# A change to a kernel

A Trainium2 kernel in raw Bass. Each change is traced through the code before it is run; then its result is given, and at the end why.

## The inputs

The reference program's inputs, by name, type and shape:

~~~text
x: float32 [32, 256, 512]
ctx_512: float32 [32, 256, 256]
L0_xattn_Wq: float32 [512, 512]
L0_xattn_bq: float32 [512]
L0_xattn_Wk: float32 [256, 512]
L0_xattn_bk: float32 [512]
L0_xattn_Wv: float32 [256, 512]
L0_xattn_bv: float32 [512]
L0_xattn_gamma: float32 [512]
L0_xattn_beta: float32 [512]
L1_xattn_Wq: float32 [512, 512]
L1_xattn_bq: float32 [512]
L1_xattn_Wk: float32 [256, 512]
L1_xattn_bk: float32 [512]
L1_xattn_Wv: float32 [256, 512]
L1_xattn_bv: float32 [512]
L1_xattn_Wo: float32 [512, 512]
L1_xattn_bo: float32 [512]
~~~

## The kernel

This version passes the check below. Parts that the changes do not touch are left out, as marked.

~~~python
from contextlib import ExitStack
import concourse.bass as bass
from concourse import mybir
F32 = mybir.dt.float32
F32R = mybir.dt.float32r
ALU = mybir.AluOpType
ACT = mybir.ActivationFunctionType
AX_X = mybir.AxisListType.X
P = 128
BANKS = 8
LOWEST = -3.4028235e38
EPS = 1e-6
# ... lines 13 to 17 left out
          + [("pr", 2), ("pc", 0), ("pr", 3), ("pc", 1)] + tiles("out", 4))
PREP0 = tiles("wqT0", 4) + tiles("wkT0", 2) + tiles("wqk0", 2) + tiles("u0", 1)
# ... lines 20 to 33 left out
BANK = place_banks()
def front_only(order):
    return [t for t in order if t[0] in FRONT]
def insert_after(order, tile, extra):
    at = order.index(tile) + 1
# ... lines 39 to 43 left out
class Iteration:
    def __init__(self, pairs, known, j=None):
        self.pairs, self.known, self.j = pairs, known, j
        self.front = j is not None or known < pairs
        self.back = j is not None or known > 0
        self.parity = known % 2
    def times(self, per, plus):
        return self.known * per + plus if self.j is None else self.j * (2 * per) + (self.known * per + plus)
# ... lines 52 to 63 left out
def two_cross_attentions(nc, x, ctx, wq0, bq0, wk0, bk0, wv0, bv0, gamma, beta,
                         wq1, bq1, wk1, bk1, wv1, bv1, wo1, bo1, out):
    S, T, D = x.shape
    M, C = ctx.shape[1:]
    PAIRS = S // 2
    KD, KC = D // P, C // P
    J = 2 * T // P
# ... lines 71 to 76 left out
    with ExitStack() as whole:
        def sb(name, shape, dt=F32, scope=whole):
            return scope.enter_context(nc.sbuf_tensor(name, shape, dt))
        def pair(name, shape, scope=whole):
            return sb(name + "_hi", shape, F32R, scope), sb(name + "_lo", shape, F32R, scope)
        def sem(name):
            return whole.enter_context(nc.semaphore(name))
        psum = [whole.enter_context(nc.psum_tensor(f"bank{b}", [P, 512], F32)) for b in range(BANKS)]
        ident = sb("ident", [P, P])
        ones_r = sb("ones_r", [P, P], F32R)
        WQK = [pair("wqk0", [P, KD, C]), pair("wqk1", [P, KD, C])]
        WV0 = pair("wv0", [P, KC, D])
        WVO = pair("wvo", [P, KC, D])
# ... lines 90 to 96 stand in the diff
        gscale = sb("gscale", [P, KD])
        XN = [sb("x_even", [P, J, D]), sb("x_odd", [P, J, D])]
        ctxn = sb("ctxn", [P, J, C])
        XT = pair("xT", [P, KD, J * P])
# ... lines 101 to 107 stand in the diff
        RB = sb("rb", [P, J * P])
        mx0, neg0, sum0, rinv0 = (sb(n, [P, J]) for n in ("mx0", "neg0", "sum0", "rinv0"))
        r1, mx1, top1, neg1, sum1, rinv1 = (sb(n, [P, J]) for n in ("r1", "mx1", "top1", "neg1", "sum1", "rinv1"))
        stats = sb("stats", [P, J, 6])
# ... lines 112 to 116 left out
        CT_even, CN_even = pair("cT_even", [P, KC, J * P]), pair("cn_even", [P, J, C])
        with ExitStack() as stage0:
            wq0_sb = sb("wq0_sb", [P, KD, D], scope=stage0)
            wk0_sb = sb("wk0_sb", [P, KC, D], scope=stage0)
# ... lines 121 to 128 stand in the diff
        CT, CN = [CT_even, CT_odd], [CN_even, CN_odd]
        with ExitStack() as stage1:
            wq1_sb = sb("wq1_sb", [P, KD, D], scope=stage1)
            wqT1 = sb("wqT1", [P, KD, D], scope=stage1)
            wk1_sb = sb("wk1_sb", [P, KC, D], scope=stage1)
            wkT1 = sb("wkT1", [P, KD, C], scope=stage1)
            wv1_sb = sb("wv1_sb", [P, KC, D], scope=stage1)
            wvT1 = sb("wvT1", [P, KD, C], scope=stage1)
            wo1_sb = sb("wo1_sb", [P, KD, D], scope=stage1)
            bo1_b = sb("bo1_b", [P, D], scope=stage1)
# ... lines 139 to 141 left out
            bk1_b = sb("bk1_b", [P, D], scope=stage1)
            betaq = sb("betaq", [P, KD], scope=stage1)
            dots = [sb(f"dots{n}", [P, KD + KC + 1], scope=stage1) for n in range(2)]
# ... lines 145 to 150 left out
        filled = [sem(f"filled{b}") for b in range(BANKS)]
        emptied = [sem(f"emptied{b}") for b in range(BANKS)]
        x_loaded = [sem("x_even_loaded"), sem("x_odd_loaded")]
        ctx_loaded = sem("ctx_loaded")
        ROWS = 4
        rows_in_or_stored = sem("rows_in_or_stored")
        wq0_loaded = [sem(f"wq0_block{k}_loaded") for k in range(KD)]
        loaded = {n: sem(f"{n}_loaded") for n in
                  ("wk0", "wv0", "rows0", "rows1", "cols", "wq1", "wk1", "wv1", "wo1")}
        ident_ready, consts_ready, zeroed = sem("ident_ready"), sem("consts_ready"), sem("zeroed")
        wv0_hi, wv0_ready, gscale_ready = sem("wv0_rounded"), sem("wv0_ready"), sem("gscale_ready")
        dots_ready, u_ready, c_ready = sem("dots_ready"), sem("u_ready"), sem("c_ready")
        beta_ready = sem("beta_ready")
        prep_hi = sem("prep_hi")
        hi = {n: sem(f"{n}_hi_ready") for n in ("xT", "cT", "cn", "y", "w", "wc", "nT", "y1", "pt", "pc")}
# ... lines 166 to 173 stand in the diff
        mx1_ready, top1_ready, neg1_ready, rinv1_ready = (sem("mx1_ready"), sem("top1_ready"),
                                                          sem("neg1_ready"), sem("rinv1_ready"))
        scaled_ready, resid_ready = sem("scaled_ready"), sem("resid_ready")
        block = whole.enter_context(nc.Block())
        def at(tile):
            return psum[BANK[tile]]
        def wait_filled(eng, it, name, k=0):
            eng.wait_ge(filled[BANK[name, k]], it.fill((name, k)))
        def wait_emptied(eng, it, name, k=0):
            eng.wait_ge(emptied[BANK[name, k]], it.fill((name, k)))
# ... lines 184 to 191 left out
        def _(sp):
# ... lines 193 to 202 left out
            sp.dma_start(wk0_sb[:], wk0.rearrange("(k p) e -> p k e", p=P)).then_inc(loaded["wk0"], 16)
            for t, v in ((bq0_b, bq0), (bk0_b, bk0)):
                sp.dma_start(t[:], v.partition_broadcast(P)).then_inc(loaded["rows0"], 16)
            sp.dma_start(XN[0][:], rows_of(x_rows, 0)).then_inc(x_loaded[0], 16)
            sp.dma_start(ctxn[:], rows_of(ctx_rows, 0)).then_inc(ctx_loaded, 16)
            sp.dma_start(wv0_sb[:], wv0.rearrange("(k p) e -> p k e", p=P)).then_inc(loaded["wv0"], 16)
            for t, v in ((bv0_b, bv0), (gamma_b, gamma), (beta_b, beta), (bo1_b, bo1)):
                sp.dma_start(t[:], v.partition_broadcast(P)).then_inc(rows_in_or_stored, 16)
            sp.dma_start(wq1_sb[:], wq1.rearrange("(k p) e -> p k e", p=P)).then_inc(loaded["wq1"], 16)
            for t, v in ((bq1_b, bq1), (bk1_b, bk1)):
                sp.dma_start(t[:], v.partition_broadcast(P)).then_inc(loaded["rows1"], 16)
            with nc.allow_non_contiguous_dma("two vectors, one element per partition"):
                for t, v in ((gamma_col, gamma), (bv1_col, bv1)):
                    sp.dma_start(t[:], by_partition(v)).then_inc(loaded["cols"], 16)
            sp.dma_start(wk1_sb[:], wk1.rearrange("(k p) e -> p k e", p=P)).then_inc(loaded["wk1"], 16)
            sp.dma_start(wv1_sb[:], wv1.rearrange("(k p) e -> p k e", p=P)).then_inc(loaded["wv1"], 16)
            sp.dma_start(wo1_sb[:], wo1.rearrange("(k p) e -> p k e", p=P)).then_inc(loaded["wo1"], 16)
            def iteration(it):
# ... lines 221 to 229 left out
                if more:
                    if it.back:
                        sp.wait_ge(n_ready, n_made)
                    sp.dma_start(XN[1 - it.parity][:], rows_of(x_rows, upcoming))\
                        .then_inc(x_loaded[1 - it.parity], 16)
                    sp.wait_ge(filled[BANK["cT", KC - 1]], cT_filled)
                    sp.wait_ge(cn_lo, cn_cut)
                    sp.dma_start(ctxn[:], rows_of(ctx_rows, upcoming)).then_inc(ctx_loaded, 16)
                if it.back:
                    for j in range(J):
                        sp.wait_ge(emptied[BANK["out", j]], out_made[j])
                    sp.dma_start(rows_of(out_rows, finished), R[:]).then_inc(rows_in_or_stored, 16)
            run(sp, iteration)
            sp.wait_ge(rows_in_or_stored, 16 * (ROWS + PAIRS))
        @block.tensor
        def _(pe):
            def begin(it, name, k=0):
                n = it.fill((name, k))
                if it.j is not None or n > 1:
                    pe.wait_ge(emptied[BANK[name, k]], n - 1)
                return at((name, k))
            def end(mm, name, k=0):
                mm.then_inc(filled[BANK[name, k]], 1)
            def passes(w, m):
                return ((w[0], m[0]), (w[0], m[1]), (w[1], m[0]))
            def product(dst, terms, last=True, first=True):
                for n, (w, m) in enumerate(terms):
                    mm = pe.matmul(dst, w, m, start=first and n == 0, stop=last and n == len(terms) - 1)
                return mm
            def transposes(it, name, k, blocks):
                dst = begin(it, name, k)
                for n, src in enumerate(blocks):
# ... lines 262 to 278 stand in the diff
                pe.wait_ge(arrived, 16)
                for g in range(2):
# ... lines 281 to 288 stand in the diff
                    pe.wait_ge(wq0_loaded[k], 16)
                    for e in range(KD):
                        mm = pe.transpose(at(("wqT0", e))[:, k * P:(k + 1) * P], wq0_sb[:, k, e * P:(e + 1) * P],
                                          ident[:])
                        if k == KD - 1:
                            end(mm, "wqT0", e)
                transpose_kv(it, "wkT0", wk0_sb, loaded["wk0"])
                weight_products(it, 0, wqT0, wkT0)
                pe.wait_ge(u_ready, 1)
                spread(it, "u0", terms[0])
            def prepare1a(it):
                pe.wait_ge(loaded["wq1"], 16)
                for e in range(KD):
                    transposes(it, "wqT1", e, [wq1_sb[:, k, e * P:(e + 1) * P] for k in range(KD)])
                transpose_kv(it, "wkT1", wk1_sb, loaded["wk1"])
# ... lines 304 to 310 stand in the diff
            def prepare1c(it):
                for g in range(2):
                    wait_emptied(pe, it, "wvT1", g)
                pe.wait_ge(loaded["wo1"], 16)
                pe.wait_ge(loaded["cols"], 16 * 2)
                for c in range(KC):
                    dst = begin(it, "wvo", c)
                    end(product(dst[:, :D], [(wvT1[:, h, c * P:(c + 1) * P], wo1_sb[:, h, :])
                                             for h in range(KD)]), "wvo", c)
                dst = begin(it, "bo1")
                end(product(dst[:, :D], [(bv1_col[:, h:h + 1].to_broadcast([P, P]), wo1_sb[:, h, :])
                                         for h in range(KD)]), "bo1")
            def transpose_inputs(it):
                xn = XN[it.parity]
                pe.wait_ge(x_loaded[it.parity], it.loads())
                for k in range(KD):
                    transposes(it, "xT", k, [xn[:, j, k * P:(k + 1) * P] for j in range(J)])
                pe.wait_ge(ctx_loaded, it.times(16, 16))
                for c in range(KC):
                    transposes(it, "cT", c, [ctxn[:, j, c * P:(c + 1) * P] for j in range(J)])
            def transpose_n(it):
                pe.wait_ge(n_ready, it.times(J, 0))
                for k in range(KD):
                    transposes(it, "nT", k, [N[:, j, k * P:(k + 1) * P] for j in range(J)])
            def project(it, name, source, wqk, src):
                dst = [begin(it, name, c) for c in range(KC)]
                for k in range(KD):
                    wait_emptied(pe, it, source, k)
                    for c in range(KC):
                        w = [h[:, k, c * P:(c + 1) * P] for h in wqk]
                        mm = product(dst[c][:], passes(w, [h[:, k, :] for h in src]),
# ... lines 342 to 344 left out
            def spread_r0(it):
                pe.wait_ge(r0s_ready, it.times(1, 1))
                spread(it, "rb", r0s)
            def scores0(it):
# ... lines 349 to 353 left out
                for b in range(2):
                    dst = begin(it, "s0", b)
                    for mt in range(RM):
                        m0 = b * M + mt * P
                        part = dst[:, mt * T:(mt + 1) * T]
                        terms = []
# ... lines 360 to 362 left out
                        mm = product(part, terms)
                    end(mm, "s0", b)
            def scores1(it):
# ... lines 366 to 368 left out
                for b in range(2):
                    dst = begin(it, "s1", b)
                    for tt in range(RT):
                        t0 = b * T + tt * P
                        terms = []
# ... lines 374 to 376 left out
                        mm = product(dst[:, tt * M:(tt + 1) * M], terms)
                    end(mm, "s1", b)
            def weigh(it, name, b, cn, probs):
                dst = begin(it, name, b)
                for ct in range(KC):
                    terms = []
# ... lines 383 to 385 left out
                    mm = product(dst[:, ct * T:(ct + 1) * T], terms)
                end(mm, name, b)
            def weigh0(it, b):
                pe.wait_ge(w_lo, it.times(2 * RM, (b + 1) * RM))
                if b == 0:
                    pe.wait_ge(cn_lo, it.times(1, 1))
                weigh(it, "wc", b, CN[it.parity], W)
            def row_sums(it):
                dst = begin(it, "rs")
                end(product(dst[:], [(ones_r[:], h[:, :, mt, :]) for mt in range(RM) for h in W]), "rs")
# ... lines 396 to 398 left out
            def apply(it, name, source, j, left, right):
                b, tt = divmod(j, RT)
                if tt == 0:
                    wait_emptied(pe, it, source, b)
                dst = begin(it, name, j)
# ... lines 404 to 413 stand in the diff
                if begin_it:
                    prepare0(it)
                if it.front:
                    transpose_inputs(it)
                    project(it, "y", "xT", WQK[0], XT)
                if begin_it:
                    prepare1a(it)
                if it.back:
# ... lines 422 to 427 left out
                if it.back:
                    project(it, "y1", "nT", WQK[1], NT)
                if it.front:
                    weigh0(it, 0)
                    weigh0(it, 1)
                    row_sums(it)
                if it.back:
                    scores1(it)
# ... lines 436 to 442 stand in the diff
                    transpose_probs(it, 0)
                    transpose_probs(it, 1)
                for b in range(2):
                    if it.front:
                        apply(it, "pr", "wc", 2 + b, WC, WV0)
                    if it.back:
                        wait_emptied(pe, it, "pt", b)
                        weigh(it, "pc", b, CN[1 - it.parity], PT)
                if begin_it:
# ... lines 452 to 459 left out
        def _(act):
# ... lines 461 to 469 left out
            def prep_copy(it, name, k, dst, scale=1.0):
                wait_filled(act, it, name, k)
                src = at((name, k))[:, 0:dst.free_size()] if len(dst.shape) == 2 else at((name, k))[:]
                act.activation(dst, src, ACT.Copy, scale=scale).then_inc(emptied[BANK[name, k]], 1)
            def two(t, g):
                return t[:, 2 * g:2 * g + 2, :].rearrange("p k c -> p (k c)")
            def round_weights(it, L, k, scale):
                g, h = divmod(k, 2)
                wait_filled(act, it, f"wqk{L}", g)
# ... lines 479 to 488 stand in the diff
            def prepare1a(it):
                for e in range(KD):
                    prep_copy(it, "wqT1", e, wqT1[:, e, :])
                for g in range(2):
                    prep_copy(it, "wkT1", g, two(wkT1, g))
            def prepare1b(it):
                for g in range(2):
                    prep_copy(it, "wvT1", g, two(wvT1, g))
                act.wait_ge(gscale_ready, 1)
                for k in range(KD):
                    round_weights(it, 1, k, gscale[:, k:k + 1])
                prep_copy(it, "u1", 0, u_b[1][:])
# ... lines 501 to 514 stand in the diff
            def softmax0(it):
                for b in range(2):
                    act.wait_ge(neg0_ready, it.times(2, b + 1))
                    for mt in range(RM):
# ... lines 519 to 522 left out
                for b in range(2):
                    act.wait_ge(rinv0_ready, it.times(2, b + 1))
                    for mt in range(RM):
                        q = b * RM + mt
                        act.activation(W[0][:, b, mt, :], E0[:, b, mt, :], ACT.Copy,
                                       scale=rinv0[:, q:q + 1]).then_inc(hi["w"], 1)
            def softmax1(it):
                for b in range(2):
                    act.wait_ge(neg1_ready, it.times(2, b - 1))
                    for tt in range(RT):
                        q = b * RT + tt
# ... lines 534 to 539 stand in the diff
                    act.activation(prod[j % 2][:], prod[j % 2][:], ACT.Copy,
                                   accum_out=r1[:, j:j + 1]).then_inc(r1_ready, 1)
            def halves(t, b):
                return t[:, b].rearrange("p k t -> p (k t)")
            def iteration(it):
                begin_it = it.j is None and it.known == 0
                if begin_it:
                    prepare0(it)
                if it.front:
                    for k in range(KD):
                        round_bank(it, "xT", k, XT[0][:, k, :])
                    for c in range(KC):
# ... lines 552 to 557 stand in the diff
                    prepare1a(it)
                if it.back:
                    for k in range(KD):
                        round_bank(it, "nT", k, NT[0][:, k, :])
                if it.front:
                    prep_copy(it, "rb", 0, RB[:])
                if it.back:
                    row_terms(it, (0, 1))
# ... lines 566 to 572 stand in the diff
                    for c in range(KC):
                        round_bank(it, "y1", c, Y1[0][:, c, :], bias=ccol[1][:, c:c + 1])
# ... lines 575 to 586 stand in the diff
                        round_bank(it, "pc", b, halves(PC[0], b))
            run(act, iteration)
        @block.vector
        def _(dve):
            rounded = {"prep": 0, "dots": 0}
            def low(it, name, k, dst, high, bias=None, scale=None, per=0, back=0):
                dve.wait_ge(hi[name], it.times(per, k + 1 - back * per))
                src = at((name, k))[:]
# ... lines 595 to 598 left out
                i.then_inc(emptied[BANK[name, k]], 1)
            def low_weights(it, name, k, parts, bank_parts, scales):
# ... lines 601 to 604 left out
                i.then_inc(emptied[BANK[name, k]], 1)
# ... lines 606 to 611 left out
            def dot(dst, a, b):
                n = rounded["dots"]
                rounded["dots"] += 1
                if n >= J:
                    dve.wait_ge(dots_ready, n - J + 1)
                i = dve.tensor_tensor_reduce(N[:, n % J, :], a, b, 1.0, 0.0, ALU.mult, ALU.add, dst)
                i.then_inc(dots_ready, 1)
            def dots_done():
                dve.wait_ge(dots_ready, rounded["dots"])
            def wq_bk(L, wq, bk):
                for k in range(KD):
                    dot(dots[L][:, k:k + 1], wq[:, k, :], bk[:])
            def wk_bq(L, wk, bq, bk):
                for c in range(KC):
                    dot(dots[L][:, KD + c:KD + c + 1], wk[:, c, :], bq[:])
                dot(dots[L][:, KD + KC:], bk[:], bq[:])
# ... lines 628 to 633 stand in the diff
                for k in range(KD):
                    dve.wait_ge(wq0_loaded[k], 16)
                wq_bk(0, wq0_sb, bk0_b)
                dots_done()
                dve.tensor_scalar(terms[0][:, :KD], dots[0][:, :KD], SCALE, None, ALU.mult).then_inc(u_ready, 1)
                low_wqk(it, 0, lambda k: SCALE)
# ... lines 640 to 661 stand in the diff
                    wait_emptied(dve, it, "wqT1", e)
                    dot(betaq[:, e:e + 1], wqT1[:, e, :], beta_b[:])
                dots_done()
            def prepare1b(it):
                low_wqk(it, 1, lambda k: gscale[:, k:k + 1])
                wait_filled(dve, it, "q1")
                dve.tensor_tensor(bq1_b[:], at(("q1", 0))[:], bq1_b[:], ALU.add).then_inc(emptied[BANK["q1", 0]], 1)
            def column_terms1(it):
                wait_emptied(dve, it, "q1")
                dve.wait_ge(loaded["wk1"], 16)
                wk_bq(1, wk1_sb, bq1_b, bk1_b)
            def prepare1c(it):
# ... lines 674 to 676 left out
                dve.wait_ge(rows_in_or_stored, 16 * ROWS)
                dve.tensor_tensor(bo1_b[:], at(("bo1", 0))[:, 0:D], bo1_b[:], ALU.add)\
                   .then_inc(emptied[BANK["bo1", 0]], 1)
                wait_emptied(dve, it, "bo1")
                dve.tensor_tensor(beta_b[:], beta_b[:], bo1_b[:], ALU.add).then_inc(beta_ready, 1)
            def row_terms0(it):
                dve.wait_ge(x_loaded[it.parity], it.loads())
                if it.j is None and it.known == 0:
                    wait_emptied(dve, it, "u0")
                for j in range(J):
                    if it.j is not None or it.known or j:
                        dve.wait_ge(r0_ready, it.times(J, j))
                    dve.tensor_tensor_reduce(RB[:], XN[it.parity][:, j, :], u_b[0][:], 1.0, 0.0, ALU.mult,
                                             ALU.add, r0[:, j:j + 1]).then_inc(r0_ready, 1)
                dve.wait_ge(r0_ready, it.times(J, J))
                dve.tensor_scalar(r0s[:], r0[:], ccol[0][:, KC:KC + 1], None, ALU.add).then_inc(r0s_ready, 1)
            def maxima0(it):
                for b in range(2):
# ... lines 695 to 698 left out
                    for mt in range(RM):
# ... lines 700 to 703 left out
                        i.then_inc(*((emptied[BANK["s0", b]], 1) if mt == RM - 1 else (mx0_ready, 1)))
                    dve.wait_ge(mx0_ready, it.times(2, b + 1))
                    wait_emptied(dve, it, "s0", b)
                    q = slice(b * RM, (b + 1) * RM)
                    dve.tensor_scalar(neg0[:, q], mx0[:, q], -1.0, None, ALU.mult).then_inc(neg0_ready, 1)
            def maxima1(it):
                s = ccol[1][:, KC:KC + 1]
                dve.wait_ge(r1_ready, it.times(J, 0))
                for b in range(2):
# ... lines 713 to 716 left out
                    dve.wait_ge(mx1_ready, it.times(2, b - 1))
                    dve.scalar_tensor_tensor(top1[:, q], r1[:, q], s, mx1[:, q], ALU.add, ALU.add)\
                       .then_inc(top1_ready, 1)
                    dve.wait_ge(top1_ready, it.times(2, b - 1))
                    dve.scalar_tensor_tensor(neg1[:, q], r1[:, q], s, top1[:, q], ALU.add, ALU.subtract)\
                       .then_inc(neg1_ready, 1)
            def normalise0(it):
                for b in range(2):
                    dve.wait_ge(exp0_ready, it.times(2, b + 1))
                    q = slice(b * RM, (b + 1) * RM)
                    dve.reciprocal(rinv0[:, q], sum0[:, q]).then_inc(rinv0_ready, 1)
                for b in range(2):
                    for mt in range(RM):
                        q = b * RM + mt
                        dve.wait_ge(hi["w"], it.times(2 * RM, q + 1))
                        dve.scalar_tensor_tensor(W[1][:, b, mt, :], E0[:, b, mt, :], rinv0[:, q:q + 1],
                                                 W[0][:, b, mt, :].bitcast(F32), ALU.mult, ALU.subtract)\
                           .then_inc(w_lo, 1)
            def norm_and_output(it):
# ... lines 736 to 741 stand in the diff
                    wait_emptied(dve, it, "pr", j)
                    dve.bn_stats(stats[:, j, :], xn[:, j, :]).then_inc(stats_ready, 1)
                def aggregate(b):
                    for j in range(b * RT, (b + 1) * RT):
                        dve.bn_aggr(mv[:, j, :], stats[:, j, :]).then_inc(mv_ready, 1)
                    dve.wait_ge(mv_ready, it.times(J, (b + 1) * RT))
                    q = slice(b * RT, (b + 1) * RT)
                    dve.tensor_scalar(var_eps[:, q], mv[:, q, 1], EPS, None, ALU.add).then_inc(var_ready, 1)
                def normalise(j):
                    dve.wait_ge(rstd_ready, it.times(2, j // RT + 1))
                    dve.tensor_scalar(N[:, j, :], xn[:, j, :], mv[:, j, 0:1], rstd[:, j:j + 1], ALU.subtract,
                                      ALU.mult).then_inc(n_ready, 1)
                def output(j):
                    wait_filled(dve, it, "out", j)
                    dve.wait_ge(resid_ready, it.times(J, j + 1 - J))
                    dve.scalar_tensor_tensor(R[:, j, :], at(("out", j))[:], rinv1[:, j:j + 1], R[:, j, :],
                                             ALU.mult, ALU.add).then_inc(emptied[BANK["out", j]], 1)
# ... lines 759 to 772 left out
                if it.front:
                    dve.wait_ge(stats_ready, it.times(J, RT))
# ... lines 775 to 779 left out
                if it.front:
                    if it.back:
                        wait_filled(dve, it, "nT", KD - 1)
                        dve.wait_ge(scaled_ready, it.times(J, 0))
# ... lines 784 to 787 left out
                if it.back:
                    cut_pc(1)
                    dve.wait_ge(rinv1_ready, it.times(1, 0))
                    output(0)
                if it.front:
                    dve.wait_ge(stats_ready, it.times(J, J))
# ... lines 794 to 807 left out
            def iteration(it):
                begin_it = it.j is None and it.known == 0
                if begin_it:
                    prepare0(it)
                if it.front:
                    for k in range(KD):
                        low(it, "xT", k, XT[1][:, k, :], XT[0][:, k, :], per=KD)
                    for c in range(KC):
                        low(it, "cT", c, CT[it.parity][1][:, c, :], CT[it.parity][0][:, c, :], per=KC)
                    row_terms0(it)
                    for c in range(KC):
# ... lines 819 to 824 stand in the diff
                if it.front:
                    maxima0(it)
                if begin_it:
                    beta_wq1(it)
# ... lines 829 to 835 stand in the diff
                        low(it, "y1", c, Y1[1][:, c, :], Y1[0][:, c, :], bias=ccol[1][:, c:c + 1], per=KC, back=1)
# ... lines 837 to 846 stand in the diff
                    maxima1(it)
                norm_and_output(it)
                if begin_it:
                    prepare1c(it)
            run(dve, iteration)
        @block.gpsimd
        def _(pool):
            pool.memset(ones_r[:].bitcast(F32), 1.0).then_inc(consts_ready, 1)
            pool.memset(ident[:], 0.0).then_inc(ident_ready, 1)
# ... lines 856 to 862 stand in the diff
                pool.wait_ge(hi["cn"], it.times(1, 1))
                pool.tensor_tensor(CN[it.parity][1][:], ctxn[:], CN[it.parity][0][:].bitcast(F32), ALU.subtract)\
                    .then_inc(cn_lo, 1)
            def rstds(it):
                for b in range(2):
                    pool.wait_ge(var_ready, it.times(2, b + 1))
                    q = slice(b * RT, (b + 1) * RT)
                    pool.tensor_tensor(rstd[:, q], var_eps[:, q], minus_half[:, q], ALU.pow).then_inc(rstd_ready, 1)
            def row_products(it):
                for j in range(J):
                    pool.wait_ge(n_ready, it.times(J, j + 1 - J))
# ... lines 874 to 883 stand in the diff
            def iteration(it):
                if it.front:
# ... lines 886 to 892 stand in the diff
                if it.j is None and it.known == 0:
                    iteration(it)
                    wait_emptied(pool, it, "u1")
# ... lines 896 to 902 left out
def kernel(**inputs):
# ... lines 904 to 909 left out
    for name in _INS:
        a = _np.ascontiguousarray(inputs[name])
        arrays[f"in_{name}_dram"] = a
        args.append(nc.dram_tensor(f"in_{name}_dram", a.shape, _mybir.dt.from_np(a.dtype), kind="ExternalInput").ap())
    args.append(nc.dram_tensor("out_0_dram", inputs['x'].shape, _mybir.dt.float32, kind="ExternalOutput").ap())
# ... lines 915 to 917 left out
~~~

## The check

Each version is built for the chip and then run in the instruction-level simulator with its race detector on. The run must end, and the outputs must be finite and agree with the reference within bounds. A version can fail by a data race, a semaphore race, a deadlock, NaN or inf, wrong values, a read of memory that it has not written, or a refusal by the build. The simulator fills memory that was never written with NaN and refuses most reads of bytes that still belong to an earlier tile. The race detector takes semaphore waits and drains, with what follows from them, as order. Queue order serves between TensorE's matmuls and transposes, except in the row-tile case below; on another engine it does not order a compute instruction's write after an earlier compute instruction's read, whatever the distance. It also counts as data races, when nothing orders them, two engines on one PSUM bank and 32-partition quadrant, reads included; two matmuls from different row tiles of one tiling mode into one bank and quadrant; and two Pool instructions in which different Q7 cores both read or both write the same 16 partitions, the cores being counted from each operand's start partition. A wait on an engine's compute instruction covers its earlier compute instructions. Most reads of SBUF or PSUM bytes last written under another tensor's name are refused, padding included.

## Change 1, to the kernel above

~~~diff
--- before.py
+++ after.py
@@ -90,7 +90,7 @@
         terms = [sb("terms0", [P, KD + KC + 1]), sb("terms1", [P, KD + KC + 1])]
         ccol = [t[:, KD:KD + KC + 1] for t in terms]
         u_b = [sb("u0_b", [P, D]), sb("u1_b", [P, D])]
-        bv0_rows = sb("bv0_rows", [P, D], F32R)
+        bv0_b = sb("bv0_b", [P, D])
         gamma_b = sb("gamma_b", [P, D])
         beta_b = sb("beta_b", [P, D])
         gamma_col, bv1_col = sb("gamma_col", [P, KD]), sb("bv1_col", [P, KD])
@@ -101,7 +101,8 @@
         Y = pair("y", [P, KC, J * P])
         E0 = sb("e0", [P, 2, RM, T])
         N = sb("n", [P, J, D])
-        RS = sb("rs", [P, J * P], F32R)
+        diag = sb("diag", [P, J * P])
+        rs = sb("rs", [P, J])
         prod = [sb("prod0", [P, D]), sb("prod1", [P, D])]
         r0 = sb("r0", [P, J])
         r0s = sb("r0s", [P, J])
@@ -121,8 +122,6 @@
             wv0_sb = sb("wv0_sb", [P, KC, D], scope=stage0)
             wqT0 = sb("wqT0", [P, KD, D], scope=stage0)
             wkT0 = sb("wkT0", [P, KD, C], scope=stage0)
-            bv0_b = sb("bv0_b", [P, D], scope=stage0)
-            bv0_hi = sb("bv0_hi", [P, D], F32R, scope=stage0)
         CT_odd, CN_odd = pair("cT_odd", [P, KC, J * P]), pair("cn_odd", [P, J, C])
         W = pair("w", [P, 2, RM, T])
         WC = pair("wc", [P, 2, KC, T])
@@ -166,8 +165,7 @@
         cn_lo, w_lo = sem("cn_lo_ready"), sem("w_lo_ready")
         r0_ready, r0s_ready, exp0_ready = sem("r0_ready"), sem("r0s_ready"), sem("exp0_ready")
         mx0_ready, neg0_ready, rinv0_ready = sem("mx0_ready"), sem("neg0_ready"), sem("rinv0_ready")
-        bv0_rounded, bv0_zeroed, bv0_ready = sem("bv0_rounded"), sem("bv0_zeroed"), sem("bv0_ready")
-        rs_hi_ready = sem("rs_hi_ready")
+        bias_ready, x_biased = sem("bias_ready"), sem("x_biased")
         stats_ready, mv_ready = sem("stats_ready"), sem("mv_ready")
         var_ready, rstd_ready, n_ready = sem("var_ready"), sem("rstd_ready"), sem("n_ready")
         prod_ready, r1_ready = sem("prod_ready"), sem("r1_ready")
@@ -262,17 +260,18 @@
                     mm = pe.transpose(dst[:, n * P:(n + 1) * P], src, ident[:])
                 end(mm, name, k)
             def weight_products(it, L, wqT, wkT):
-                for h in range(KD):
-                    wait_emptied(pe, it, f"wqT{L}", h)
-                for h in range(KC):
-                    wait_emptied(pe, it, f"wkT{L}", h)
-                for g in range(KD // 2):
-                    dst = begin(it, f"wqk{L}", g)
-                    for h in range(2):
-                        k = 2 * g + h
-                        mm = product(dst[:, h * C:(h + 1) * C],
-                                     [(wqT[:, e, k * P:(k + 1) * P], wkT[:, e, :]) for e in range(KD)])
-                    end(mm, f"wqk{L}", g)
+                for k in range(KD):
+                    g, h = divmod(k, 2)
+                    if h == 0:
+                        dst = begin(it, f"wqk{L}", g)
+                    for e in range(KD):
+                        if k == 0:
+                            wait_emptied(pe, it, f"wqT{L}", e)
+                            wait_emptied(pe, it, f"wkT{L}", e // 2)
+                        mm = pe.matmul(dst[:, h * C:(h + 1) * C], wqT[:, e, k * P:(k + 1) * P], wkT[:, e, :],
+                                       start=e == 0, stop=e == KD - 1)
+                    if h == 1:
+                        end(mm, f"wqk{L}", g)
             def spread(it, name, columns):
                 transposes(it, name, 0, [columns[:, k:k + 1].to_broadcast([P, P]) for k in range(KD)])
             def transpose_kv(it, name, w, arrived):
@@ -281,8 +280,8 @@
                     transposes(it, name, g, [w[:, c, e * P:(e + 1) * P]
                                              for e in (2 * g, 2 * g + 1) for c in range(KC)])
             def warm_up():
-                for _ in range(24):
-                    pe.matmul(psum[0][:, 0:P], ones_r[:], ones_r[:], start=True, stop=True)
+                for _ in range(8):
+                    pe.matmul(psum[0][:], ones_r[:], ones_r[:, 0:1].to_broadcast([P, 512]), start=True, stop=True)
             def prepare0(it):
                 pe.wait_ge(ident_ready, 2)
                 for k in range(KD):
@@ -304,7 +303,7 @@
             def prepare1b(it):
                 transpose_kv(it, "wvT1", wv1_sb, loaded["wv1"])
                 weight_products(it, 1, wqT1, wkT1)
-                pe.wait_ge(dots_ready, (KD + KC + 1) + KD + KD)
+                pe.wait_ge(dots_ready, (KD + KC + 1) + KD)
                 spread(it, "q1", betaq)
                 pe.wait_ge(u_ready, 2)
                 spread(it, "u1", terms[1])
@@ -404,10 +403,6 @@
                 terms = []
                 for ct in range(KC):
                     terms += passes([h[:, b, ct, tt * P:(tt + 1) * P] for h in left], [h[:, ct, :] for h in right])
-                if name == "pr":
-                    if j == 0:
-                        wait_emptied(pe, it, "rs")
-                    terms.append((RS[:, j * P:(j + 1) * P], bv0_rows[:]))
                 end(product(dst[:], terms), name, j)
             def iteration(it):
                 begin_it = it.j is None and it.known == 0
@@ -436,7 +431,6 @@
                 if it.front:
                     if begin_it:
                         pe.wait_ge(wv0_ready, 1)
-                        pe.wait_ge(bv0_ready, 3)
                     apply(it, "pr", "wc", 0, WC, WV0)
                     apply(it, "pr", "wc", 1, WC, WV0)
                 if it.back:
@@ -479,10 +473,9 @@
                 act.activation(WQK[L][0][:, k, :], at((f"wqk{L}", g))[:, h * C:(h + 1) * C], ACT.Copy,
                                scale=scale).then_inc(prep_hi, 1)
             def prepare0(it):
-                for e in range(KD):
+                for e in (0, 2):
                     prep_copy(it, "wqT0", e, wqT0[:, e, :])
-                for g in range(2):
-                    prep_copy(it, "wkT0", g, two(wkT0, g))
+                prep_copy(it, "wkT0", 0, two(wkT0, 0))
                 for k in range(KD):
                     round_weights(it, 0, k, SCALE)
                 prep_copy(it, "u0", 0, u_b[0][:])
@@ -501,14 +494,6 @@
             def cut_v0(it):
                 act.wait_ge(loaded["wv0"], 16)
                 act.activation(WV0[0][:], wv0_sb[:], ACT.Copy).then_inc(wv0_hi, 1)
-                act.wait_ge(rows_in_or_stored, 16 * ROWS)
-                act.activation(bv0_hi[:], bv0_b[:], ACT.Copy).then_inc(bv0_rounded, 1)
-                act.wait_ge(bv0_rounded, 1)
-                act.wait_ge(bv0_zeroed, 1)
-                for row in (0, 32):
-                    act.activation(bv0_rows[row:row + 1, :], bv0_hi[row:row + 1, :].bitcast(F32), ACT.Copy)\
-                       .then_inc(bv0_ready, 1)
-                act.wait_ge(bv0_ready, 3)
             def prepare1c(it):
                 for c in range(KC):
                     round_bank(it, "wvo", c, WVO[0][:, c, :])
@@ -534,6 +519,13 @@
                         e = act.activation(E1[:, b, tt, :], at(("s1", b))[:, tt * M:(tt + 1) * M], ACT.Exp,
                                            bias=neg1[:, q:q + 1], accum_out=sum1[:, q:q + 1])
                     e.then_inc(emptied[BANK["s1", b]], 1)
+            def biases(it, blocks):
+                if blocks[0] == 0:
+                    wait_emptied(act, it, "rs")
+                for j in blocks:
+                    if j >= 2:
+                        act.wait_ge(x_biased, it.times(J, j - 1))
+                    act.activation(prod[j % 2][:], bv0_b[:], ACT.Copy, scale=rs[:, j:j + 1]).then_inc(bias_ready, 1)
             def row_terms(it, blocks):
                 for j in blocks:
                     act.wait_ge(prod_ready, it.times(J, j + 1 - J))
@@ -552,6 +544,8 @@
                         round_bank(it, "cT", c, CT[it.parity][0][:, c, :])
                     act.wait_ge(ctx_loaded, it.times(16, 16))
                     act.activation(CN[it.parity][0][:], ctxn[:], ACT.Copy).then_inc(hi["cn"], 1)
+                    if begin_it:
+                        cut_v0(it)
                     for c in range(KC):
                         round_bank(it, "y", c, Y[0][:, c, :], bias=ccol[0][:, c:c + 1])
                 if begin_it:
@@ -566,7 +560,6 @@
                 if it.front:
                     softmax0(it)
                 if begin_it:
-                    cut_v0(it)
                     prepare1b(it)
                 if it.back:
                     row_terms(it, (2, 3))
@@ -575,12 +568,16 @@
                 if it.front:
                     for b in range(2):
                         round_bank(it, "wc", b, halves(WC[0], b))
-                    wait_filled(act, it, "rs")
-                    act.activation(RS[:], at(("rs", 0))[:], ACT.Copy).then_inc(rs_hi_ready, 1)
+                    if begin_it:
+                        act.wait_ge(rows_in_or_stored, 16 * ROWS)
+                    biases(it, (0, 1))
                 if begin_it:
                     prepare1c(it)
                 if it.back:
                     softmax1(it)
+                if it.front:
+                    biases(it, (2, 3))
+                if it.back:
                     for b in range(2):
                         round_bank(it, "pt", b, halves(PT[0], b))
                     for b in range(2):
@@ -628,6 +625,12 @@
                 dots_done()
                 dve.tensor_scalar(ccol[L], dots[L][:, KD:], SCALE, None, ALU.mult).then_inc(c_ready, 1)
             def prepare0(it):
+                for e in (1, 3):
+                    wait_filled(dve, it, "wqT0", e)
+                    dve.tensor_copy(wqT0[:, e, :], at(("wqT0", e))[:]).then_inc(emptied[BANK["wqT0", e]], 1)
+                wait_filled(dve, it, "wkT0", 1)
+                dve.tensor_copy(wkT0[:, 2:4, :].rearrange("p k c -> p (k c)"), at(("wkT0", 1))[:])\
+                   .then_inc(emptied[BANK["wkT0", 1]], 1)
                 dve.wait_ge(loaded["rows0"], 16 * 2)
                 dve.wait_ge(loaded["wk0"], 16)
                 wk_bq(0, wk0_sb, bq0_b, bk0_b)
@@ -640,22 +643,16 @@
             def prepare1a(it):
                 dve.wait_ge(loaded["cols"], 16 * 2)
                 dve.tensor_scalar(gscale[:], gamma_col[:], SCALE, None, ALU.mult).then_inc(gscale_ready, 1)
+            def cut_v0(it):
+                dve.wait_ge(wv0_hi, 1)
+                dve.tensor_tensor(WV0[1][:], wv0_sb[:], WV0[0][:].bitcast(F32), ALU.subtract).then_inc(wv0_ready, 1)
+            def row_terms1(it):
                 dve.wait_ge(loaded["wq1"], 16)
                 dve.wait_ge(loaded["rows1"], 16 * 2)
                 wq_bk(1, wq1_sb, bk1_b)
                 dots_done()
                 dve.wait_ge(gscale_ready, 1)
                 dve.tensor_tensor(terms[1][:, :KD], dots[1][:, :KD], gscale[:], ALU.mult).then_inc(u_ready, 1)
-            def cut_v0(it):
-                dve.wait_ge(bv0_rounded, 1)
-                dve.wait_ge(bv0_zeroed, 1)
-                row = slice(64, 65)
-                dve.tensor_tensor(bv0_rows[row, :], bv0_b[row, :], bv0_hi[row, :].bitcast(F32), ALU.subtract)\
-                   .then_inc(bv0_ready, 1)
-                dve.wait_ge(wv0_hi, 1)
-                dve.tensor_tensor(WV0[1][:], wv0_sb[:], WV0[0][:].bitcast(F32), ALU.subtract).then_inc(wv0_ready, 1)
-                dve.wait_ge(bv0_ready, 3)
-                dve.wait_ge(wv0_ready, 1)
             def beta_wq1(it):
                 dve.wait_ge(rows_in_or_stored, 16 * ROWS)
                 for e in range(KD):
@@ -736,6 +733,7 @@
                 xn = XN[it.parity]
                 def add(j):
                     wait_filled(dve, it, "pr", j)
+                    dve.wait_ge(x_biased, it.times(J, j + 1))
                     dve.tensor_tensor(xn[:, j, :], at(("pr", j))[:], xn[:, j, :], ALU.add)\
                        .then_inc(emptied[BANK["pr", j]], 1)
                 def statistics(j):
@@ -819,6 +817,7 @@
                         low(it, "y", c, Y[1][:, c, :], Y[0][:, c, :], bias=ccol[0][:, c:c + 1], per=KC)
                 if begin_it:
                     prepare1a(it)
+                    cut_v0(it)
                 if it.back:
                     for k in range(KD):
                         low(it, "nT", k, NT[1][:, k, :], NT[0][:, k, :], per=KD, back=1)
@@ -829,7 +828,7 @@
                 if it.front:
                     normalise0(it)
                 if begin_it:
-                    cut_v0(it)
+                    row_terms1(it)
                     prepare1b(it)
                 if it.back:
                     for c in range(KC):
@@ -837,10 +836,12 @@
                 if it.front:
                     for b in range(2):
                         low(it, "wc", b, halves(WC[1], b), halves(WC[0], b), per=2)
-                    dve.wait_ge(rs_hi_ready, it.times(1, 1))
-                    q = slice(32, 64)
-                    dve.tensor_tensor(RS[q, :], at(("rs", 0))[q, :], RS[q, :].bitcast(F32), ALU.subtract)\
-                       .then_inc(emptied[BANK["rs", 0]], 1)
+                    wait_filled(dve, it, "rs")
+                    for j in range(J):
+                        q = slice(j * P, (j + 1) * P)
+                        i = dve.tensor_tensor_reduce(diag[:, q], at(("rs", 0))[:, q], ident[:], 1.0, 0.0, ALU.mult,
+                                                     ALU.add, rs[:, j:j + 1])
+                    i.then_inc(emptied[BANK["rs", 0]], 1)
                 if begin_it:
                     column_terms1(it)
                 if it.back:
@@ -856,7 +857,6 @@
             pool.wait_ge(ident_ready, 1)
             pool.affine_select(out=ident[:], in_=ident[:], compare_op=ALU.not_equal, fill=1.0, base=0,
                                pattern=[[-1, P]], channel_multiplier=1).then_inc(ident_ready, 1)
-            pool.memset(bv0_rows[:].bitcast(F32), 0.0).then_inc(bv0_zeroed, 1)
             pool.memset(minus_half[:], -0.5).then_inc(consts_ready, 1)
             pool.wait_ge(consts_ready, 2)
             def cut_ctx(it):
@@ -874,10 +874,16 @@
                     if j >= 2:
                         pool.wait_ge(r1_ready, it.times(J, j - 1 - J))
                     pool.tensor_tensor(prod[j % 2][:], N[:, j, :], u_b[1][:], ALU.mult).then_inc(prod_ready, 1)
-            def residual(it):
+            def add_bias(it):
+                xn = XN[it.parity]
+                for j in range(J):
+                    pool.wait_ge(bias_ready, it.times(J, j + 1))
+                    pool.tensor_tensor(xn[:, j, :], prod[j % 2][:], xn[:, j, :], ALU.add).then_inc(x_biased, 1)
+            def scale_n(it):
                 pool.wait_ge(rows_in_or_stored, it.times(16, 16 * (ROWS - 1)))
                 for j in range(J):
                     pool.tensor_tensor(R[:, j, :], N[:, j, :], gamma_b[:], ALU.mult).then_inc(scaled_ready, 1)
+            def add_beta(it):
                 for j in range(J):
                     pool.wait_ge(scaled_ready, it.times(J, j + 1 - J))
                     pool.tensor_tensor(R[:, j, :], R[:, j, :], beta_b[:], ALU.add).then_inc(resid_ready, 1)
@@ -886,7 +892,11 @@
                     cut_ctx(it)
                 if it.back:
                     row_products(it)
-                    residual(it)
+                    scale_n(it)
+                if it.front:
+                    add_bias(it)
+                if it.back:
+                    add_beta(it)
                 if it.front:
                     rstds(it)
             def guarded(it):
~~~

### Trace

1. Hunks in order.
 - `bv0_rows` becomes a permanent F32 `bv0_b`. `RS` becomes `diag` [P, J*P] plus `rs` [P, J]. Stage 0 loses `bv0_b` and `bv0_hi`.
 - Semaphores `bv0_*` and `rs_hi_ready` go; `bias_ready` and `x_biased` come.
 - `weight_products` waits per `e`. `warm_up` has 8 wide matmuls. The `dots_ready` wait in PE `prepare1b` drops by KD.
 - `apply` loses its bias matmul and the wait on `rs`, and PE's `iteration` loses the wait on `bv0_ready`.
 - ACT `prepare0` keeps wqT0 0, 2 and wkT0 0. `cut_v0` moves before the `y` rounding. `biases` writes `prod`.
 - DVE copies wqT0 1, 3 and wkT0 1. `cut_v0` moves earlier, and the wq1 dots move into `row_terms1`. `add` waits on `x_biased`. The diagonal of bank `rs` is reduced into `rs`.
 - Pool loses a memset, gains `add_bias`, and splits `residual`.

2. Sizes and space. `tiles("wqT0", 4)` and the index patterns give KD=4, KC=2, J=4, D=512, C=T=M=256, RT=RM=2. The permanent 2 KiB buffers swap one for one, and `rs` adds 16 bytes. The printed large buffers come to 123 KiB up to CT_even/CN_even, plus 32 KiB for CT_odd, CN_odd, W and WC. What follows stage 1 is left out, so the total cannot be formed. Growth is 16 bytes, 32 if padded.

3. Do the stage 0 overlays still line up? wq0_sb covers 0–8 KiB, wk0_sb 8–12, wv0_sb 12–16, wqT0 16–24 and wkT0 24–28. CT_odd takes 0–8, CN_odd 8–16, W 16–24 and WC 24–32. Stage 0 now ends at 28, and stage 1 still starts at 32. W is written in `softmax0` and `normalise0`, long after ACT waited for `wqk0` filled, which covers PE's reads of wqT0. CN_odd's low part lies on wv0_sb, read by DVE's `cut_v0`. Pool writes it in iteration 1, after `wait_emptied(pool, it, "u1")`. That emptying follows PE's `u_ready` ≥ 2, which DVE raises after `cut_v0`. Ordered.

4. `weight_products`: wkT tile g holds e = 2g and 2g+1, so `e // 2` is 0,0,1,1 and names the right tile. At k=0 all four wqT waits happen, and later k rely on TensorE queue order. Halves h=0 and h=1 share a bank, but h=0's sum is complete before h=1's start clears the bits. The accumulation is intact.

5. `dots_ready`. Stage 0 gives KC+1 = 3 and then KD = 4, making 7. `beta_wq1` now runs before `row_terms1`, so the beta dots are counts 8 to 11. PE waits for 7+4 = 11, which is exact. `u_ready` 2 now comes after `normalise0`. Can PE's `prepare1b` block that? `normalise0` needs only `softmax0`, which needs s0. PE already waited there for beta dots that DVE issues after `maxima0`, so scores0 precedes it. ACT's `prepare1b` also follows `softmax0`. No cycle.

6. DVE's early copies: `wait_filled(dve, it, "wqT0", e)`, then `tensor_copy` of 512 fp32 from PSUM to SBUF, then `emptied`. ACT and DVE take different tiles. ACT takes 0, 2, wkT0 0 and DVE takes 1, 3, wkT0 1; neither needs the other first. The wider `warm_up` writes one bank of 512 columns, and later writers of it are on the same queue. The F32R moving operand has step 0. The Trainium skill does not say that a moving operand may not repeat; 512 columns meets the one-bank bound of its PSUM page. The call of `warm_up` is in a left-out part.

7. Values. `row_sums` puts the sum for column n on every partition. `tensor_tensor_reduce(diag[:, q], at(("rs", 0))[:, q], ident[:] ...)` leaves rs[p, j] as the sum for row j*128+p. It has one PSUM input, and all operands start at partition 0. `ident` reaches DVE through PE's `ident_ready` wait. Then prod = bv0 * rs and xn += prod, the same bias term as the removed matmul gave. The increment on the last of four reduces covers the earlier ones.

8. `prod` in a steady iteration, as a race question. ACT `row_terms(2)` reads and writes prod[0]; `biases(0)` later writes it on the same queue, which alone does not order it. But DVE `low` of y1 waits for `hi["y1"]`, raised by ACT after `row_terms`. DVE's rs reduce follows that and raises `emptied`, and `biases` begins with `wait_emptied(act, it, "rs")`. This closes it. For j=2, `x_biased` ≥ 4*known+1 says Pool has read prod[0]; j=3 asks for +2.

9. Pool's next `row_products(0)` overwrites prod[0], which `add_bias(2)` read. It waits for `n_ready`; DVE's `normalise` waited for `rstd_ready`, which Pool raises after all of `add_bias`. Ordered. In the first iteration prod has no earlier user. `rs` is rewritten next iteration only after DVE's adds waited for all `x_biased`, which cover ACT's reads.

10. XN: Pool adds in place. PE's transposes and DVE's `row_terms0` precede the rs reduce, hence `bias_ready`. DVE's `add` waits for j+1. The reload of XN is still held by `n_ready`. Pool's two operands use partitions 0–127, so each core touches only its own.

11. Deadlock, steady: Pool goes scale_n, add_bias, add_beta, rstds. `biases(2, 3)` stands after `softmax1`, which needs neg1 from `maxima1`, before any `add`. `scaled_ready` comes before `add_bias`. `resid_ready` comes after it, and `output` needs it only after `cut_pc(1)`, which needs ACT's later `pc`. Free of a cycle.

12. Deadlock, first iteration: `prepare1c` on ACT precedes `biases(2, 3)`. ACT waits for wvo filled, and PE's `begin` for wvo waits for the previous tile in its bank. If that tile were pr 2 or pr 3, its emptying needs x_biased 3, hence `biases(2)`, a circle. `place_banks` is left out. Before wvo come wc 0, 1, rs and pr 0 to 3, so with eight banks older ones exist, and pr 0 and 1 need only `biases(0, 1)`. bo1 is emptied by DVE, and ACT does not wait for it. This stays unseen, not shown.

13. `bv0_b` is read after `rows_in_or_stored` ≥ 64, four loads of 16; the first store is issued only in iteration 1, behind ACT's wait. `wv0_ready` still guards PE, and it covers ACT's WV0[0] through `wv0_hi`. Stage 1's `wq1_sb`, now read later, is overlaid only by tensors whose writers follow `n_ready` or u1.

14. No fault is shown by the printed lines. The riskiest new access is ACT's write of `prod` in `biases`, closed by `wait_emptied(act, it, "rs")` and `x_biased`. The residual doubt is a hang in the first iteration through the banks of wvo. The forecast is a pass.

Verdict before the run: it passes the check (chance of passing: 77 in 100).

### Result

The version passed the check.

## Why change 1 passed

A near version deadlocked:

~~~text
DeadlockException: Deadlock detected!
simulate(): machine quiescent with 18 timeline(s) still parked — deadlock:
  Core 0: ACT waits for DVE, DVE waits for ACT.
  The program has branches, so an instruction said to be still to come may never run.
  Core 0: ACT is stuck at I-1729 (EventSemaphore, just before kernel.py:465): bv0_ready (Sem164) is 2 and must be >= 3. DVE I-2172 (TensorTensor, kernel.py:654) would add 1, but
~~~

From that version to this one (the hunks that bear on the fault; 13 others are left out):

~~~diff
--- before.py
+++ after.py
@@ -502,12 +495,4 @@
                 act.wait_ge(loaded["wv0"], 16)
                 act.activation(WV0[0][:], wv0_sb[:], ACT.Copy).then_inc(wv0_hi, 1)
-                act.wait_ge(rows_in_or_stored, 16 * ROWS)
-                act.activation(bv0_hi[:], bv0_b[:], ACT.Copy).then_inc(bv0_rounded, 1)
-                act.wait_ge(bv0_rounded, 1)
-                act.wait_ge(bv0_zeroed, 1)
-                for row in (0, 32):
-                    act.activation(bv0_rows[row:row + 1, :], bv0_hi[row:row + 1, :].bitcast(F32), ACT.Copy)\
-                       .then_inc(bv0_ready, 1)
-                act.wait_ge(bv0_ready, 3)
             def prepare1c(it):
                 for c in range(KC):
@@ -649,13 +645,6 @@
                 dve.tensor_scalar(gscale[:], gamma_col[:], SCALE, None, ALU.mult).then_inc(gscale_ready, 1)
             def cut_v0(it):
-                dve.wait_ge(bv0_rounded, 1)
-                dve.wait_ge(bv0_zeroed, 1)
-                row = slice(64, 65)
-                dve.tensor_tensor(bv0_rows[row, :], bv0_b[row, :], bv0_hi[row, :].bitcast(F32), ALU.subtract)\
-                   .then_inc(bv0_ready, 1)
                 dve.wait_ge(wv0_hi, 1)
                 dve.tensor_tensor(WV0[1][:], wv0_sb[:], WV0[0][:].bitcast(F32), ALU.subtract).then_inc(wv0_ready, 1)
-                dve.wait_ge(bv0_ready, 3)
-                dve.wait_ge(wv0_ready, 1)
             def row_terms1(it):
                 dve.wait_ge(loaded["wq1"], 16)
~~~

The easiest place to break is ACT's `cut_v0`, which now runs in the first iteration before `round_bank(it, "y", ...)`. DVE's `cut_v0` stays behind `low(it, "y", ...)`, and `low` begins with `dve.wait_ge(hi[name], ...)`, raised by ACT's `y` rounding. So ACT's `cut_v0` must not wait for DVE's. Here it waits only for `loaded["wv0"]`, a load the printed SP code issues with no wait on ACT or DVE. DVE's half then needs only `wv0_hi`, which ACT has already raised.

The near version has the same placement, since the printed hunks, those that bear on the fault, do not touch it, but its ACT `cut_v0` ended in `act.wait_ge(bv0_ready, 3)`. ACT's copies of rows 0 and 32 gave 2; the third increment was DVE's subtraction on row 64, inside DVE's `cut_v0`. The message shows exactly that: `bv0_ready` is 2, must be 3, and DVE I-2172 would add 1. DVE's own parked instruction is cut off; it is likely the `hi["y"]` wait.

In the kernel before the change the same wait was harmless: ACT's `cut_v0` followed `softmax0` and DVE's followed `normalise0`, so `y` was already rounded. The deciding rule comes from the code: each engine issues its stream in order, so a wait must not precede the increment its partner needs first.

On a chip. No chip run of this version is shown, and a pass in the simulator leaves that open.

The trace in hindsight. The forecast was right. No step, however, took up the place where the near version broke: step 1 listed the move of `cut_v0` before the `y` rounding, and steps 11 and 12 looked for hangs elsewhere, around `biases`, `scaled_ready`, `resid_ready` and the bank of `wvo`. Step 13 touched `wv0_ready` for order, not for a cycle. Steps 5 and 8 to 10 closed the dot counts (3 + 4 + 4 = 11), the reuse of `prod` and the in-place add on XN.

The pass settles step 12's doubt about a hang through `wvo` in the simulator. That step rested on the left-out `place_banks`; step 6's call of `warm_up` and step 13's stage 1 overlays rested on left-out lines too.

To carry over. When a block is moved earlier on one engine, list every wait in it that its counterpart on another engine must meet, and check that the counterpart does not sit behind a wait on work the first engine issues only after the moved block.
